# A change to a kernel

A Trainium2 kernel in raw Bass. Each change is traced through the code before it is run; then its result is given, and at the end why.

## The inputs

From the reference program:

~~~python
kernel_name = 'mk_sandwich_d2_jaxref_r8_67a172'
~~~

The reference program's inputs, by name, type and shape:

~~~text
L0_attn_x: float32 [16, 256, 128]
L0_attn_wq: float32 [128, 128]
L0_attn_wkv: float32 [256, 128]
L0_attn_wo: float32 [128, 128]
L0_attn_gamma: float32 [128]
L0_attn_beta: float32 [128]
L0_ffn_in_proj_w: float32 [384, 128]
L0_ffn_in_proj_b: float32 [384]
L0_ffn_out_w: float32 [128, 128]
L0_ffn_out_b: float32 [128]
L0_ffn_ln1_g: float32 [128]
L0_ffn_ln1_b: float32 [128]
L0_ffn_router_w: float32 [8, 128]
L0_ffn_router_b: float32 [8]
L0_ffn_w1: float32 [8, 128, 128]
L0_ffn_b1: float32 [8, 128]
L0_ffn_w2: float32 [8, 128, 128]
L0_ffn_b2: float32 [8, 128]
L0_ffn_ln2_g: float32 [128]
L0_ffn_ln2_b: float32 [128]
L1_attn_ln_g: float32 [128]
L1_attn_ln_b: float32 [128]
L1_attn_W_in: float32 [128, 256]
L1_attn_conv_w: float32 [128, 1, 4]
L1_attn_conv_b: float32 [128]
L1_attn_dt_w: float32 [128, 128]
L1_attn_dt_b: float32 [128]
L1_attn_B_w: float32 [128, 16]
L1_attn_C_w: float32 [128, 16]
L1_attn_log_A: float32 [128]
L1_attn_D_param: float32 [128]
L1_attn_W_out: float32 [128, 128]
L1_ffn_w1_w: float32 [512, 128]
L1_ffn_w1_s: float32 [512]
L1_ffn_w2_w: float32 [512, 128]
L1_ffn_w2_s: float32 [512]
L1_ffn_h1_w: float32 [512, 512]
L1_ffn_h1_s: float32 [512]
L1_ffn_h2_w: float32 [512, 512]
L1_ffn_h2_s: float32 [512]
L1_ffn_w3_w: float32 [128, 512]
L1_ffn_w3_s: float32 [128]
~~~

## The kernel

This version passes the check below. Parts that the changes do not touch are left out, as marked.

~~~python
from contextlib import ExitStack
import concourse.bass as bass
from concourse import mybir
F32 = mybir.dt.float32
BF16 = mybir.dt.bfloat16
F32R = mybir.dt.float32r
U32 = mybir.dt.uint32
ALU = mybir.AluOpType
ACT = mybir.ActivationFunctionType
AX = mybir.AxisListType
P = 128
D = 128
NB, NT = 16, 256
HD = 8
G = 4
BLK = 32
# ... lines 17 to 21 left out
CH = 8
NCH = NT // CH
HID = 4
# ... lines 25 to 27 left out
LANES = (0, 1)
ITER = NB // 2
PP = {}
for _name, _n in (("bq", 1), ("bk", 1), ("bv", 1), ("b1", NE), ("ln_g", 1), ("ln_b", 1), ("conv_w", 4), ("conv_b", 1),
                  ("dt_b", 1), ("log_A", 1), ("D_param", 1), ("w1_s", HID), ("w2_s", HID), ("h1_s", HID), ("h2_s", HID)):
# ... lines 33 to 35 left out
HALF = CH // 2
PAIR = NCH * CH
WIDE, BC_AT = HALF * 8 * CH, HALF * 8 * (CH + HALF)
class Chain:
    def __init__(self, eng, sem):
        self.eng, self.sem, self.count = eng, sem, 0
    def clear(self):
        self.eng.sem_clear(self.sem)
        self.count = 0
    def link(self, ins):
        self.count += 1
        ins.then_inc(self.sem, 1)
        self.eng.wait_ge(self.sem, self.count)
def pipelined(eng, step, ahead, behind, tiles, turn=2, straight=False):
# ... lines 50 to 55 left out
    lo, hi = behind, tiles - ahead
    turns = (hi - lo) // turn
    for n in range(-ahead, lo):
        one(n)
    with eng.Fori(0, turns) as i:
        for k in range(turn):
            step(i * turn + (lo + k), (lo + k) % turn, lambda d: True)
    for n in range(lo + turn * turns, tiles + behind):
# ... lines 64 to 66 left out
class LayerNorm:
    def __init__(self, name, k, sb, sem, lanes=2):
# ... lines 69 to 74 left out
        self.mv_ready = sem(f"{name}_mv_ready")
        self.rstd_ready = sem(f"{name}_rstd_ready")
    def stats(self, dve, chain, src, l):
        for b in range(self.k):
            last = dve.bn_stats(self.st[l][:, b, :], src(b))
# ... lines 80 to 82 left out
        last.then_inc(self.mv_ready, 1)
    def rstd(self, pool, chain, eps, half, l, n):
        pool.wait_ge(self.mv_ready, n)
        chain.link(pool.tensor_tensor(self.ve[l][:, :], self.mv[l][:, :, 1], eps[:, 0:self.k], ALU.add))
        pool.tensor_tensor(self.rs[l][:, :], self.ve[l][:, :], half[:, 0:self.k], ALU.pow).then_inc(self.rstd_ready, 1)
    def rstd_and_shift(self, pool, chain, eps, half, minus, l, n):
        pool.wait_ge(self.mv_ready, n)
        chain.link(pool.tensor_tensor(self.ve[l][:, :], self.mv[l][:, :, 1], eps[:, 0:self.k], ALU.add))
        chain.link(pool.tensor_tensor(self.rs[l][:, :], self.ve[l][:, :], half[:, 0:self.k], ALU.pow))
        chain.link(pool.tensor_tensor(self.nm[l][:, :], self.mv[l][:, :, 0], self.rs[l][:, :], ALU.mult))
        pool.tensor_tensor(self.nm[l][:, :], self.nm[l][:, :], minus[:, 0:self.k], ALU.mult).then_inc(self.rstd_ready, 1)
    def apply_act(self, act, out, src, l, n):
        act.wait_ge(self.rstd_ready, n)
        for b in range(self.k):
            last = act.activation(out(b), src(b), ACT.Identity, bias=self.nm[l][:, b:b + 1], scale=self.rs[l][:, b:b + 1])
        return last
    def apply(self, dve, out, src, l, n, scale=None):
        rs = self.rs if scale is None else scale
        dve.wait_ge(self.rstd_ready, n)
        for b in range(self.k):
            last = dve.tensor_scalar(out(b), src(b), self.mv[l][:, b, 0:1], rs[l][:, b:b + 1],
                                     ALU.subtract, ALU.mult)
        return last
def build(nc, a, out):
    with ExitStack() as ctx:
# ... lines 108 to 111 left out
        ps = ctx.enter_context(nc.psum_tensor("ps", [P, 8, 512], F32))
# ... lines 113 to 129 left out
        ones = sb("ones", [P, P])
# ... lines 131 to 133 left out
        w_m1 = sb("w_m1", [P, HID * D])
        w_m2 = sb("w_m2", [P, HID * D])
        w_h1 = sb("w_h1", [P, HID, HID * D])
        w_h2 = sb("w_h2", [P, HID, HID * D])
# ... lines 138 to 141 left out
        hid = sb("hid", [P, HID, 4 * P])
        ctx.close()
        ctx = outer
        h0_h, h0_l = (sb(n, [P, HID, 4 * P], F32R) for n in ("h0_h", "h0_l"))
        w_m3 = sb("w_m3", [P, HID, D])
        w3_s = sb("w3_s", [P, HID, D])
# ... lines 148 to 215 left out
        a_ln1, a_ln2, a_ln3, b_ln0, b_ln1, b_ln2, b_ln3 = (
            LayerNorm(n, 2, sb, lambda m: outer.enter_context(nc.semaphore(m)))
# ... lines 218 to 220 left out
        wm_h, wm_l = (sb(n, [P, 2, HID * D], F32R) for n in ("wm_h", "wm_l"))
        wh_h, wh_l = (sb(n, [P, 2, HID, HID * D], F32R) for n in ("wh_h", "wh_l"))
        new = lambda m: outer.enter_context(nc.semaphore(m))
        c_ve, c_rs = ([sb(f"{n}{k}", [P, 2, 2]) for k in range(4)] for n in ("c_ve", "c_rs"))
        c_ln1, c_ln2 = (LayerNorm(n, 2, sb, new, 4) for n in ("c_ln1", "c_ln2"))
# ... lines 226 to 230 left out
        prod = [sb(f"prod{l}", [P, HALF * 8 * (CH + HALF)]) for l in LANES]
# ... lines 232 to 237 left out
        term = [sb(f"term{l}", [P, HALF * NCH * (CH + HALF)]) for l in LANES]
# ... lines 239 to 244 left out
        h1_h, h1_l = (sb(n, [P, HID, 4 * P], F32R) for n in ("h1_h", "h1_l"))
# ... lines 246 to 254 left out
        hid_behind = sb("hid_behind", [P, HID, 4 * P])
# ... lines 256 to 258 left out
        for w, whole in ((0, w_h1), (1, w_h2)):
            last_weights += [(wh_h[:, w, m, :], wh_l[:, w, m, :], whole[:, m, :]) for m in range(HID)]
# ... lines 261 to 273 left out
        SEMS = """a_xn a_t_ps a_xh a_xl b_xh b_xl a_qk_ps a_v_ps a_qT a_hbd a_vbd a_s_ps a_tau a_m_ps a_msgT a_y_ps
            a_y a_zn a_z a_o a_x a_stored b_xn b_xb b_t_ps b_qk_ps b_v_ps b_kT b_hbd b_vT b_vbd b_s_ps b_sm b_ex
            b_pT b_m_ps b_ctx b_ctxt_ps b_msgT b_y b_y_ps b_zn b_h b_ht_ps b_hT b_hTl b_l_ps b_lg b_le b_hot b_hott_ps b_hotT b_on b_z b_o
            b_x c_xn_ c_t_ps c_xT_ c_in_ps c_zs_ c_xs_ c_dt_ps c_b_ps c_c_ps c_zb_ c_sp_
            c_dt_ c_dec c_bcT c_prod c_g1_ps c_term c_ys c_xd c_cbd c_wall c_wt_ps c_u c_yi1 c_bbd c_xr c_br_ps c_wendT c_st_ps
            c_hs c_hct_ps c_hcT c_yi_ps c_y c_out_ps c_o_ c_x d_xn_ d_t_ps d_xh d_xl d_y_ps d_yr d_o_ d_x d_stored""".split()
        S = {n: sem(n) for n in SEMS}
# ... lines 281 to 286 stand in the diff
        def msg_ps(b):
            return ps[:, b, 0:2 * G * (BLK + 4)].rearrange("p (k g c) -> p k g c", k=2, c=BLK + 4)
        m_gu_ps, m_gate, m_raw, m_high, m_h0, m_h1_ps, m_h1_high, m_h1, m_h2_ps, m_h2, m_split, m_low = (
            sem(n) for n in ("m_gu_ps", "m_gate", "m_raw", "m_high", "m_h0", "m_h1_ps", "m_h1_high", "m_h1", "m_h2_ps",
                             "m_h2", "m_split", "m_low"))
        def up_bank(b, m):
            if (b, m) in TAIL_UP:
                return TAIL_UP[b, m]
            return 6
        def hidden_bank(b, w, m):
# ... lines 297 to 308 stand in the diff
            return HE if n < -1 else 0
        def nth(b, m):
            return HID * b + m + 1
        x1 = nc.dram_tensor("x1", (NB, NT, D), F32, kind="Internal").ap()
        by_seq = lambda t: t.rearrange("b (h p) d -> (b h) p d", p=P)
        by_step = lambda t: t.rearrange("b (k s) d -> k s b d", s=8)
        def xblk(t, i, c):
            return t[:, bass.ds(i + c, 1), :].rearrange("p o d -> p (o d)")
        def heads(g):
            return slice(BLK * g, BLK * g + BLK)
        def pair_bank(t):
            return BR if t == 0 else BC
        def bank(l, b, lo=0, hi=512):
            return ps[:, 4 * l + b, lo:hi]
        block = ctx.enter_context(nc.Block())
        @block.sync
        def _(sp):
# ... lines 326 to 332 left out
            def weights(part):
                for dst, name in loads[part]:
                    sp.dma_start(dst, a[name]).then_inc(w_loaded[part], 16)
            def load_step(src):
                def issue(i, l):
                    for b in range(2):
                        sp.dma_start(xblk(xB, i * 4, 2 * l + b),
                                     by_step(src)[bass.ds(i * 4 + 2 * l + b, 1)].rearrange("o s b d -> (o s) b d")
# ... lines 341 to 362 left out
        def _(pool):
# ... lines 364 to 366 left out
            pool.memset(ones[:, :], 1.0).then_inc(fill_done, 1)
# ... lines 368 to 372 left out
            def scale_shift(l, n, ready, src, tmp, dst, g, b, done):
                pool.wait_ge(ready, n)
                chain.link(pool.tensor_tensor(tmp[l][:, :, :], src[l][:, :, :], row(g), ALU.mult))
                pool.tensor_tensor(dst[l][:, :, :], tmp[l][:, :, :], row(b), ALU.add).then_inc(done, 1)
# ... lines 377 to 395 left out
            def step_b(n, q, have):
# ... lines 397 to 400 left out
                if have(2):
                    b_ln1.rstd(pool, chain, eps, half, l, n + 3)
                    pool.wait_ge(S["b_zn"], n + 3)
                    chain.link(pool.tensor_tensor(t_zn[l][:, :, :], t_zn[l][:, :, :], row(3), ALU.mult))
# ... lines 405 to 420 left out
            pool.tensor_tensor(w_conv[:, :, :], w_conv[:, :, :], w_in[:, 0:D].unsqueeze(1).to_broadcast([P, 4, D]),
                               ALU.mult).then_inc(zero_ready, 1)
            def low_parts(i):
                hi, lo, w = last_weights[i]
                pool.wait_ge(m_split, i + 1)
                pool.tensor_tensor(lo, w, hi.bitcast(F32), ALU.subtract).then_inc(m_low, 1)
            def shifted(l, s0, width):
                src = bcT[l][:, :]
                return bass.AP(tensor=src.tensor, offset=src.offset + CH - HALF + 1,
                               ap=[list(src.ap[0]), [1, HALF], [CH, 8], [1, width]])
            def products(t):
                l = t % 2
                pool.wait_ge(S["c_bcT"], t + 1)
                if t >= 2:
                    pool.wait_ge(S["c_g1_ps"], 2 * t - 2)
                c_t = bcT[l][:, CH + 8 * CH:CH + 2 * 8 * CH].rearrange("p (c t) -> p c t", t=CH)
                wide = prod[l][:, 0:HALF * 8 * CH].rearrange("p (s c t) -> p s c t", s=HALF, t=CH)
                thin = prod[l][:, HALF * 8 * CH:HALF * 8 * (CH + HALF)].rearrange("p (s c t) -> p s c t", s=HALF, t=HALF)
                pool.tensor_tensor(wide, c_t.unsqueeze(1).to_broadcast([P, HALF, 8, CH]), shifted(l, HALF, CH), ALU.mult)
                pool.tensor_tensor(thin, c_t[:, :, HALF:CH].unsqueeze(1).to_broadcast([P, HALF, 8, HALF]),
                                   shifted(l, 0, HALF), ALU.mult).then_inc(S["c_prod"], 1)
            def scales(t):
                m = t % 4
                pool.wait_ge(c_ln1.mv_ready, t + 1)
                var = c_ln1.mv[m][:, :, 1]
                pool.tensor_tensor(c_ve[m][:, 0, :], var, eps[:, 0:2], ALU.add)
                chain.link(pool.tensor_tensor(c_ve[m][:, 1, :], var, eps1[:, :], ALU.mult))
                chain.link(pool.tensor_tensor(c_ve[m][:, 1, :], c_ve[m][:, 1, :], eps2[:, :], ALU.add))
                chain.link(pool.tensor_tensor(flat3(c_rs[m][:, :, :]), flat3(c_ve[m][:, :, :]), half[:, :], ALU.pow))
                chain.link(pool.tensor_tensor(c_ln1.nm[m][:, :], c_ln1.mv[m][:, :, 0], c_rs[m][:, 0, :], ALU.mult))
                pool.tensor_tensor(c_ln1.nm[m][:, :], c_ln1.nm[m][:, :], minus[:, 0:2], ALU.mult
                                   ).then_inc(c_ln1.rstd_ready, 1)
            def sums(t):
                l = t % 2
                pool.wait_ge(S["c_term"], 2 * t + 2)
                wide = term[l][:, 0:HALF * PAIR].rearrange("p (s c t) -> p s c t", s=HALF, t=CH)
                thin = term[l][:, HALF * PAIR:].rearrange("p (s c t) -> p s c t", s=HALF, t=HALF)
                y = wide[:, HALF - 1]
                for j in range(1, HALF):
                    chain.link(pool.tensor_tensor(y[:, :, j:CH], y[:, :, j:CH], wide[:, HALF - 1 - j, :, j:CH], ALU.add))
                for j in range(HALF, CH):
                    chain.link(pool.tensor_tensor(y[:, :, j:CH], y[:, :, j:CH], thin[:, CH - 1 - j, :, j - HALF:HALF],
                                                  ALU.add))
            def skips(t):
                l = t % 2
                pool.wait_ge(S["c_xd"], t + 1)
                y = term[l][:, (HALF - 1) * PAIR:HALF * PAIR]
# ... lines 468 to 480 left out
            def step_c(n, have):
                chain.clear()
                entering, leaving = block_of(n, 4), block_of(n, 7)
                if n == 0:
                    products(1)
                if have(-2):
                    c_ln2.rstd_and_shift(pool, chain, eps, half, minus, (n - 2) % 4, n - 1)
                if entering is not None:
                    input_scale(entering)
# ... lines 490 to 506 left out
            def tail():
                chain.clear()
                output_scale(LAST - 2)
                c_ln2.rstd_and_shift(pool, chain, eps, half, minus, (NB - 1) % 4, NB)
                stored(NB - 1)
                input_scale(LAST)
                for b in (LAST - 2, LAST - 1, LAST):
                    if b > LAST - 2:
# ... lines 515 to 535 left out
        def _(act):
# ... lines 537 to 539 left out
            for dst, name in loads["a"]:
                act.dma_start(dst, a[name]).then_inc(w_loaded["a"], 16)
            def four_heads(l, b, done, bias=None):
                src = ps[:, b, 0:NT].rearrange("p (j s) -> p j s", s=BLK)
                for h in range(4):
                    if bias is None:
                        last = act.activation(hbd[l][:, :, h, :], src, ACT.Copy, scale=headmask[:, h:h + 1])
                    else:
                        last = act.activation(hbd[l][:, :, h, :], src, ACT.Identity, bias=bias[:, h:h + 1],
# ... lines 549 to 649 left out
            def in_and_out(t):
# ... lines 651 to 654 left out
                act.activation(bcT[l][:, CH:], ps[:, pair_bank(t), BC_AT:512], ACT.Copy).then_inc(S["c_bcT"], 1)
# ... lines 656 to 665 left out
            def transposed_input(t):
# ... lines 667 to 671 left out
                src = ps[:, IN, 0:NT].rearrange("p (k t s) -> p k s t", k=2, t=CH)
                act.activation(c_xT[l][:, :, 3:3 + CH].rearrange("p (k s) t -> p k s t", k=2), src, ACT.Identity,
                               bias=vec("ln_b"), scale=vec("ln_g"))
                act.activation(c_xT[l][:, NB:NCH, 0:3], src[:, 0, :, CH - 3:CH], ACT.Identity, bias=vec("ln_b"),
# ... lines 676 to 689 left out
            def chunk_weights(t):
                act.wait_ge(S["c_wt_ps"], t + 1)
                act.activation(flat3(wendT[t % 2][:, :, :]), ps[:, STATE, 0:NT], ACT.Copy).then_inc(S["c_wendT"], 1)
# ... lines 693 to 699 left out
            def decays(t):
                l = t % 2
                act.wait_ge(S["c_dt_"], t + 1)
                act.activation(dec[l][:, 0, :, :].rearrange("p c t -> p (c t)"), dt[l][:, :], ACT.Exp, scale=negA[:, :])
                act.activation(dec[l][:, 1, :, :].rearrange("p c t -> p (c t)"), cdt[l][:, :], ACT.Exp,
                               scale=negA[:, :]).then_inc(S["c_dec"], 1)
            def output_norm(t):
                m = t % 4
                c_ln2.apply_act(act, lambda b: c_r[m][:, b, :], lambda b: c_r[m][:, b, :], m, t + 1
# ... lines 709 to 712 left out
            def fill(n, place):
# ... lines 714 to 727 left out
                if place == 1 and n == NB - 1:
                    decays(0)
            def weight_heads(n):
# ... lines 731 to 733 left out
                for hi, lo, w in last_weights[2 * n:2 * n + 2]:
                    act.activation(hi, w, ACT.Copy).then_inc(m_split, 1)
# ... lines 736 to 740 left out
            def gated(b, m):
                act.wait_ge(m_gu_ps, nth(b, m))
                act.activation(gate[m % 2][:, :], ps[:, up_bank(b, m), :], ACT.Silu, scale=vec("w1_s", m)).then_inc(m_gate, 1)
            def high0(b, m):
                if b == 0 and m == 0:
                    act.wait_ge(m_low, 2 + HID)
                act.wait_ge(m_raw, nth(b, m))
                act.activation(h0_h[:, m, :], raw[m % 2][:, :], ACT.Copy).then_inc(m_high, 1)
            def hidden1(b, m):
                act.wait_ge(m_h1_ps, nth(b, m))
                if m >= 2:
                    act.wait_ge(m_h1, nth(b, m - 2))
                chain.link(act.activation(raw[m % 2][:, :], ps[:, hidden_bank(b, 0, m), :], ACT.Gelu, scale=vec("h1_s", m)))
# ... lines 754 to 760 stand in the diff
                entering, middle, ending = block_of(n, 4), block_of(n, 5), block_of(n, 6)
                if n == 0:
# ... lines 763 to 768 stand in the diff
                    log_part(n + 1)
                if have(0):
                    skip_path(n)
                if middle is not None:
                    high0(middle, 1)
                    gated(middle, 2)
# ... lines 775 to 780 left out
                if middle is None and have(0):
                    chunk_weights(n)
                if ending is not None:
                    hidden2(ending, 2)
                    hidden2(ending, 3)
                if entering is not None:
                    turned_tokens(entering)
# ... lines 788 to 809 stand in the diff
                    output_norm(n - 2)
                if middle is not None:
                    hidden1(middle, 1)
                if entering is None and have(0):
                    states_out(n)
                if middle is not None:
                    hidden1(middle, 2)
                    hidden1(middle, 3)
                if have(2):
                    in_and_out(n + 2)
                if n < 5:
                    weight_heads(n)
# ... lines 822 to 831 stand in the diff
                hidden1(b, 1)
                turned_tokens(c)
                hidden1(b, 2)
                hidden1(b, 3)
                gated(c, 0)
                gated(c, 1)
                high0(c, 0)
                high0(c, 1)
                for m in range(HID):
                    hidden2(b, m)
                gated(c, 2)
                gated(c, 3)
                high0(c, 2)
                high0(c, 3)
                for m in range(HID):
                    hidden1(c, m)
                for m in range(HID):
# ... lines 849 to 856 left out
        def _(dve):
# ... lines 858 to 860 left out
            def split(dst_h, dst_l, src, done, before):
                dve.tensor_copy(dst_h, src).then_inc(done, 1)
                dve.wait_ge(done, before + 1)
                dve.tensor_tensor(dst_l, src, dst_h.bitcast(F32), ALU.subtract).then_inc(done, 1)
# ... lines 865 to 867 left out
            def values(l, b, done):
                chain.link(dve.transpose(vT[l][:, :], ps[:, b + 2, 0:NT]))
                dve.tensor_tensor(flat3(vbd[l][:, :, :]).rearrange("p (k h c) -> p k h c", h=4, c=HD),
                                  vT[l][:, :].rearrange("p (k c) -> p k c", c=HD).unsqueeze(2).to_broadcast([P, 4 * NBLK, 4, HD]),
                                  vmask[:, :].rearrange("p (h c) -> p h c", c=HD).unsqueeze(1).to_broadcast([P, 4 * NBLK, 4, HD]),
                                  ALU.mult).then_inc(done, 1)
# ... lines 874 to 879 left out
            def step_a(n, l, have):
# ... lines 881 to 899 left out
                if n == -3:
                    split(wa_h[:, :, :], wa_l[:, :, :], wa[:, 0:3, :], split_done, 0)
# ... lines 902 to 907 left out
                if n == 6:
                    dve.wait_ge(w_loaded["b"], W_ALL["b"])
                    split(wf_h[:, :, :], wf_l[:, :, :], wf[:, 0:3, :], split_done, 2)
                if n == 7:
                    split(we_h[:, :, :], we_l[:, :, :], w_e1[:, :, :], split_done, 4)
                if n == 8:
                    for dst, src in ((same[:, :], stage_f[2][:, :]), (negsel[:, :, :], stage_f[3][:, :, :])):
                        dve.tensor_copy(dst, src).then_inc(cast_ready, 1)
                    dve.tensor_scalar(bqm[:, :], headmask[:, :], vec("bq"), None, ALU.mult).then_inc(cast_ready, 1)
# ... lines 917 to 920 left out
            def late_filling(n, q, have):
# ... lines 922 to 953 left out
                dve.tensor_tensor(flat3(t_ctx[o][:, :, :]).rearrange("p (k h c) -> p k h c", h=4, c=HD),
                                  msg[:, :, 0:BLK].rearrange("p k (h c) -> p k h c", c=HD),
                                  rden[o][:, :, :].unsqueeze(3).to_broadcast([P, 2 * G, 4, HD]),
                                  ALU.mult).then_inc(S["b_ctx"], 1)
# ... lines 958 to 973 left out
                dve.tensor_tensor(vden[l][:, :, :, 0:BLK].rearrange("p j g (h c) -> p (j g) h c", c=HD),
# ... lines 975 to 977 left out
                                  ALU.mult).then_inc(S["b_vbd"], 1)
            def step_b(n, q, have):
# ... lines 980 to 1049 left out
                if have(3):
# ... lines 1051 to 1053 left out
                    dve.tensor_tensor(flat3(t_ctx[o][:, :, :]).rearrange("p (k h c) -> p k h c", h=4, c=HD),
                                      msg[:, :, 0:BLK].rearrange("p k (h c) -> p k h c", c=HD),
                                      rden[o][:, :, :].unsqueeze(3).to_broadcast([P, 2 * G, 4, HD]),
                                      ALU.mult).then_inc(S["b_ctx"], 1)
# ... lines 1058 to 1067 left out
                if have(4):
                    dve.tensor_tensor(vden[l][:, :, :, 0:BLK].rearrange("p j g (h c) -> p (j g) h c", c=HD),
# ... lines 1070 to 1072 left out
                                      ALU.mult).then_inc(S["b_vbd"], 1)
# ... lines 1074 to 1076 left out
            dve.tensor_scalar(negA[:, :], expA[:, :], -1.0, None, ALU.mult).then_inc(negA_ready, 1)
# ... lines 1078 to 1080 left out
            def conv_input(t):
                m = t % 4
                dve.wait_ge(c_ln1.rstd_ready, t + 1)
                for b in range(2):
                    last = dve.tensor_scalar(c_xq[t % 2][:, b, :], xblk(xB, 2 * t, b), c_ln1.mv[m][:, b, 0:1],
                                             c_rs[m][:, 1, b:b + 1], ALU.subtract, ALU.mult)
                last.then_inc(S["c_xn_"], 1)
            def decay_products(t):
# ... lines 1089 to 1091 left out
                for j in range(1, CH):
                    ins = dve.tensor_tensor(wall[l][:, :, CH - 1 - j, j:CH], dec[l][:, 0, :, j:CH],
                                            wall[l][:, :, CH - j, j - 1:CH - 1], ALU.mult)
# ... lines 1095 to 1097 left out
            def from_states(t):
                l = t % 2
                dve.wait_ge(S["c_yi_ps"], t + 1)
                dve.tensor_tensor(yi[l][:, :], ps[:, STATE, 0:NT], dec[l][:, 1, :, :].rearrange("p c t -> p (c t)"),
                                  ALU.mult).then_inc(S["c_yi1"], 1)
            def terms(t, k):
                l = t % 2
                if k == 0:
# ... lines 1106 to 1121 stand in the diff
                dve.wait_ge(S["c_yi1"], t + 1)
                chain.link(dve.tensor_tensor(yi[l][:, :], yi[l][:, :], term[l][:, (HALF - 1) * PAIR:HALF * PAIR], ALU.add))
            def gated(t):
                l = t % 2
                dve.wait_ge(S["c_zs_"], t + 1)
                by_chunk = lambda v: v.rearrange("p (k s t) -> p k s t", k=2, t=CH)
                dve.tensor_tensor(ya[l][:, :].rearrange("p (k t s) -> p k s t", k=2, t=CH), by_chunk(yi[l][:, :]),
                                  by_chunk(zs[t % 4][:, :]), ALU.mult).then_inc(S["c_y"], 1)
# ... lines 1130 to 1134 left out
            def outputs_by_chunk(t):
                dve.wait_ge(S["c_c_ps"], t + 1)
                dve.tensor_tensor(cbd[t % 2][:, :], ps[:, DT, NT:2 * NT], cmask[:, :], ALU.mult).then_inc(S["c_cbd"], 1)
            def summed_steps(t):
                l = t % 2
                dve.tensor_tensor_scan(cdt[l][:, :], first[:, :], dt[l][:, :], 0.0, ALU.mult, ALU.add
                                       ).then_inc(S["c_dt_"], 1)
            def statistics(t):
                dve.wait_ge(S["b_x"], t + 1)
                c_ln1.stats(dve, chain, lambda b: xblk(xB, 2 * t, b), t % 4)
            def weighted_input(t):
                l = t % 2
                dve.tensor_tensor(wall[l][:, :, CH - 1, :], dt[l][:, :].rearrange("p (c t) -> p c t", t=CH),
                                  xs[l][:, :].rearrange("p (c t) -> p c t", t=CH), ALU.mult).then_inc(S["c_u"], 1)
            def decay(t, k):
                return dec[t % 2][:, 1, NB * k:NB * k + NB, CH - 1].unsqueeze(1).to_broadcast([P, DS, NB])
            def carried(t):
# ... lines 1152 to 1155 left out
                chain.link(dve.tensor_tensor(hd[:, :, :], hc[t % 2][:, :, 0:NB], decay(t, 0), ALU.mult))
            def states(t):
# ... lines 1158 to 1161 left out
                chain.link(dve.tensor_tensor(hd[:, :, :], hc[l][:, :, NB:NCH], decay(t, 1), ALU.mult))
# ... lines 1163 to 1170 left out
            def inputs_by_chunk(t):
                dve.wait_ge(S["c_br_ps"], t + 1)
                dve.tensor_tensor(flat3(bbd[t % 2][:, :, :]), ps[:, BR, :], bmask[:, :, :, :].rearrange("p k n c -> p (k n c)"),
                                  ALU.mult).then_inc(S["c_bbd"], 1)
            def fill(n):
                if n == NB - 1:
# ... lines 1177 to 1179 left out
                    summed_steps(0)
                    weighted_input(0)
                    inputs_by_chunk(0)
# ... lines 1183 to 1191 left out
            def raised(b, m):
                dve.wait_ge(m_gate, nth(b, m))
                if m >= 2:
                    dve.wait_ge(m_h0, nth(b, m - 2))
                elif b >= 1:
                    dve.wait_ge(m_h1, nth(b - 1, m + 2))
                dve.scalar_tensor_tensor(out=raw[m % 2][:, :], in0=ps[:, up_bank(b, m) + 1, :], scalar=vec("w2_s", m),
                                         in1=gate[m % 2][:, :], op0=ALU.mult, op1=ALU.mult).then_inc(m_raw, 1)
            def low0(b, m):
                if b == 0 and m == 0:
                    dve.wait_ge(m_low, 2 + 2 * HID)
                dve.wait_ge(m_high, nth(b, m))
                dve.tensor_tensor(h0_l[:, m, :], raw[m % 2][:, :], h0_h[:, m, :].bitcast(F32), ALU.subtract).then_inc(m_h0, 1)
            def low1(b, m):
                dve.wait_ge(m_h1_high, nth(b, m))
                dve.tensor_tensor(h1_l[:, m, :], raw[m % 2][:, :], h1_h[:, m, :].bitcast(F32), ALU.subtract).then_inc(m_h1, 1)
            def scaled(b):
# ... lines 1209 to 1211 left out
                dve.tensor_tensor(flat3(d_y[:, :, :]), ps[:, last_bank(b), :], flat3(w3_s[:, :, :]), ALU.mult
                                  ).then_inc(S["d_yr"], 1)
            def tokens_out(b):
                dve.wait_ge(S["d_yr"], b + 1)
# ... lines 1216 to 1218 left out
            def step_c(n, have):
                chain.clear()
                entering, middle, ending, leaving = (block_of(n, k) for k in (4, 5, 6, 7))
                if entering is not None:
                    tokens_in(entering)
# ... lines 1224 to 1232 left out
                if have(0):
                    decay_products(n)
                if have(-1):
                    from_states(n - 1)
                if middle is not None:
                    low0(middle, 0)
                    low0(middle, 1)
# ... lines 1240 to 1245 stand in the diff
                    tokens_normed(entering)
                if have(1):
                    outputs_by_chunk(n + 1)
                if middle is not None:
                    low0(middle, 2)
                    if have(1):
                        summed_steps(n + 1)
                    raised(middle, 3)
                if have(0):
# ... lines 1255 to 1280 stand in the diff
                if have(-1):
                    c_ln2.stats(dve, chain, lambda b: c_r[(n - 1) % 4][:, b, :], (n - 1) % 4)
                if ending is not None:
                    scaled(ending)
                if middle is not None:
                    low1(middle, 0)
                    low1(middle, 1)
            def tail():
                chain.clear()
                b, c = LAST - 1, LAST
# ... lines 1291 to 1316 left out
                for m in range(HID):
# ... lines 1318 to 1322 left out
            for n in range(-6, NB + 1):
# ... lines 1324 to 1326 left out
                if NB - 5 <= n < NB - 1:
                    statistics(n - (NB - 5))
# ... lines 1329 to 1332 left out
        def _(pe):
            pe.wait_ge(w_loaded["a"], W_ALL["a"])
            pe.wait_ge(cast_ready, 2)
            def turn(b, src, k, ready, n, done):
                pe.wait_ge(ready, n)
                for c in range(k):
                    last = pe.transpose(ps[:, b, P * c:P * c + P], src[:, c, :], ident[:, :])
                last.then_inc(done, 1)
            def product(dst, a_h, a_l, b_h, b_l, start):
                pe.matmul(dst, a_h, b_h, start=start, stop=True, skip_group_check=True)
                pe.matmul(dst, a_l, b_h, start=False, stop=True, skip_group_check=True)
                return pe.matmul(dst, a_h, b_l, start=False, stop=True, skip_group_check=True)
# ... lines 1345 to 1349 left out
            def score(l, dst, g, j, w):
                return pe.matmul(dst, hbd[l][heads(g), j, :, :].rearrange("p h s -> p (h s)"),
                                 mov[l][heads(g), BLK * j:BLK * j + w], start=False, stop=True, skip_group_check=True)
            def out_tokens(b, src, w, done):
                for c in range(2):
                    last = pe.matmul(ps[:, b, P * c:P * c + P], src[:, P * c:P * c + P], w, start=True, stop=True)
                last.then_inc(done, 1)
            def step_a(n, l, have):
                o = 1 - l
                if have(0):
# ... lines 1360 to 1364 left out
                    for g in range(G):
                        pe.matmul(bank(l, g, 0, NBLK * SPAN), rep[heads(g), :], band[heads(g), :], start=True, stop=True)
# ... lines 1367 to 1379 left out
                if have(0):
                    pe.wait_ge(S["a_tau"], n * 2 + 2)
                    for j in range(NBLK):
                        w = SPAN if j < NBLK - 1 else BLK
                        for g in range(G):
                            last = pe.matmul(ps[heads(g), 4 * l, BLK * j:BLK * j + w], vbd[l][:, j, heads(g)],
# ... lines 1386 to 1405 left out
            def scores(n, l):
# ... lines 1407 to 1409 left out
                for g in range(G):
                    pe.matmul(ps[:, g, 0:NT], rep[heads(g), :], same[heads(g), :], start=True, stop=True)
# ... lines 1412 to 1415 left out
            def messages(n, l, b=LATE):
                pe.wait_ge(S["b_pT"], n + 1)
                pe.wait_ge(S["b_vbd"], n + 1)
                for k in range(2):
                    for g in range(G):
                        for j in range(4):
                            last = pe.matmul(msg_ps(b)[heads(j), k, g, :],
# ... lines 1423 to 1465 left out
            def step_b(n, q, have):
# ... lines 1467 to 1539 left out
                if have(3):
                    if have(1):
                        pe.wait_ge(S["b_hotT"], n + 2)
                    elif have(2):
# ... lines 1544 to 1554 left out
            def in_and_out(t):
# ... lines 1556 to 1559 left out
                for k, w in ((0, w_b), (1, w_c)):
                    for g in range(4):
                        last = pe.matmul(ps[heads(g), pair_bank(t), BC_AT + 64 * k:BC_AT + 64 * k + 64], w[:, :], xs[l][:, 64 * g:64 * g + 64],
                                         start=True, stop=True)
                last.then_inc(S["c_b_ps"], 1)
            def step_size(t):
                if t >= 3:
                    pe.wait_ge(c_ln2.mv_ready, t - 2)
# ... lines 1568 to 1598 left out
            def chunk_weights(t):
                pe.wait_ge(S["c_wall"], t + 1)
                if t >= 1:
                    pe.wait_ge(S["c_yi1"], t)
                for c in range(2):
                    last = pe.transpose(ps[:, STATE, P * c:P * c + P],
                                        wall[t % 2][:, 16 * c:16 * c + 16, :, CH - 1].rearrange("p c s -> p (c s)"), ident[:, :])
                last.then_inc(S["c_wt_ps"], 1)
            def inputs_by_chunk(t):
                pe.wait_ge(*((S["c_bbd"], t) if t >= 1 else (S["c_bcT"], 1)))
                if t >= 8 and t % 2 == 0:
                    pe.wait_ge(S["d_yr"], t // 2 - 3)
                for c in range(2):
                    last = pe.matmul(ps[:, BR, NT * c:NT * c + NT], xs[t % 2][:, P * c:P * c + P], flat3(w_bR[:, :, :]),
                                     start=True, stop=True)
                last.then_inc(S["c_br_ps"], 1)
            def chunk_states(t):
# ... lines 1616 to 1618 left out
                for c in range(2):
                    dst = ps[:, STATE, :].rearrange("p (n c) -> p n c", c=NCH)[:, :, 16 * c:16 * c + 16]
                    last = pe.matmul(dst, wendT[l][:, c, :], bbd[l][:, c, :].rearrange("p (n c) -> p n c", c=16),
                                     start=True, stop=True)
                last.then_inc(S["c_st_ps"], 1)
            def projected(t):
                pe.wait_ge(S["c_y"], t + 1)
                if t + 2 < NB:
                    pe.wait_ge(S["c_cbd"], t + 3)
# ... lines 1628 to 1643 stand in the diff
                    last = pe.transpose(ps[:, STATE, P * g:P * g + P],
                                        flat3(hc[t % 2][:, :, :]).rearrange("p (m g) -> p g m", g=4)[:, g, :], ident[:, :])
                last.then_inc(S["c_hct_ps"], 1)
            def fill(n, place):
                if place == 0 and n == NB - 3:
                    turned_input(0)
                if place == 1 and n == NB - 3:
# ... lines 1651 to 1655 left out
                if place == 1 and n == NB - 2:
                    outputs_by_chunk(0)
                    convolved(1)
                    inputs_by_chunk(0)
            def gate_and_up(b, m):
                if m == 0:
                    if b == 0:
                        pe.wait_ge(m_low, 2)
# ... lines 1664 to 1671 stand in the diff
                for w in range(2):
                    last = product(ps[:, up_bank(b, m) + w, :], wm_h[:, w, cols], wm_l[:, w, cols], d_xh[:, :], d_xl[:, :], True)
                last.then_inc(m_gu_ps, 1)
            def hidden(b, w, m):
                src_h, src_l, ready, done = ((h0_h, h0_l, m_h0, m_h1_ps), (h1_h, h1_l, m_h1, m_h2_ps))[w]
                if m == 0:
                    if b == 0:
                        pe.wait_ge(m_low, 2 + HID * (w + 1))
                    pe.wait_ge(ready, nth(b, HID - 1))
                elif m >= 2 and b < LAST - 1:
                    pe.wait_ge((m_h1_high, m_h2)[w], nth(b, m - 2))
                for k in range(HID):
                    last = product(ps[:, hidden_bank(b, w, m), :], wh_h[:, w, k, P * m:P * m + P],
                                   wh_l[:, w, k, P * m:P * m + P], src_h[:, k, :], src_l[:, k, :], k == 0)
                last.then_inc(done, 1)
            def last_product(b):
# ... lines 1688 to 1694 stand in the diff
                                         start=(k == 0), stop=(k == HID - 1))
                last.then_inc(S["d_y_ps"], 1)
            def tokens_turned(b):
                if 1 <= b < LAST:
                    pe.wait_ge(m_h2, nth(b - 1, HID - 2))
                turn(turned_bank(b), d_xn, 4, S["d_xn_"], b + 1, S["d_t_ps"])
            def step_c(n, have):
                entering, middle, ending = block_of(n, 4), block_of(n, 5), block_of(n, 6)
                if have(1):
                    in_and_out(n + 1)
                    step_size(n + 1)
                if have(2):
                    turned_input(n + 2)
                if have(-1):
# ... lines 1709 to 1723 stand in the diff
                if ending is not None:
                    hidden(ending, 1, 1)
                if have(0):
                    chunk_weights(n)
                if middle is None and have(1):
                    inputs_by_chunk(n + 1)
                if ending is not None:
# ... lines 1731 to 1736 stand in the diff
                    hidden(middle, 0, 0)
                if have(-1):
                    projected(n - 1)
                if ending is not None:
                    hidden(ending, 1, 3)
                if entering is not None:
                    tokens_turned(entering)
                if middle is None and have(1):
                    pairs(n + 1, 0)
                if middle is not None:
                    hidden(middle, 0, 1)
                if have(0):
                    turned_states(n)
                if middle is not None:
                    hidden(middle, 0, 2)
# ... lines 1752 to 1770 stand in the diff
                gate_and_up(c, 0)
                gate_and_up(c, 1)
                for m in range(HID):
                    hidden(b, 1, m)
                gate_and_up(c, 2)
                gate_and_up(c, 3)
                last_product(b)
                for m in range(HID):
                    hidden(c, 0, m)
                for m in range(HID):
# ... lines 1781 to 1788 left out
def lay_out(inp):
# ... lines 1790 to 1809 left out
    blk = lambda t: t.reshape(HID, P).T
# ... lines 1811 to 1825 left out
    for n, k in (("w_h1", "h1_w"), ("w_h2", "h2_w"), ("w_m3", "w3_w")):
        t = v["L1_ffn_" + k].T
        r[n] = t.reshape(HID, P, t.shape[1]).transpose(1, 0, 2)
    r["w3_s"] = np.broadcast_to(v["L1_ffn_w3_s"][None, None, :], (P, HID, D))
# ... lines 1830 to 1838 left out
    r["c_negsel"] = np.where(e[:, None, None] == e[None, :, None], 0.0, NEG).astype(f) * np.ones((1, 1, P), f)
# ... lines 1840 to 1858 left out
~~~

## The check

Each version is built for the chip and then run in the instruction-level simulator with its race detector on. The run must end, and the outputs must be finite and agree with the reference within bounds. A version can fail by a data race, a semaphore race, a deadlock, NaN or inf, wrong values, a read of memory that it has not written, or a refusal by the build. The simulator fills memory that was never written with NaN and refuses most reads of bytes that still belong to an earlier tile.

## Change 1, to the kernel above

~~~diff
--- before.py
+++ after.py
@@ -281,6 +281,7 @@
         he_ps, he_ready, e_done = (sem(n) for n in ("he_ps", "he_ready", "e_done"))
         IN, DT, BR, STATE, PAIRS, BC = 0, 1, 2, 3, 4, 5
         NDB = 2 * NB // 4
+        WHOLE = 4
         LAST = NDB - 1
         b_sum_read, split_done = sem("b_sum_read"), sem("split_done")
         LATE, HE, ACC = 4, 5, 7
@@ -297,12 +298,12 @@
             if b >= LAST - 1:
                 return TAIL_HIDDEN[b - LAST + 1][w][m]
             return 6 + m % 2
-        TAIL_UP = {(LAST - 1, 2): 4, (LAST - 1, 3): 2, (LAST, 0): 2, (LAST, 1): 4, (LAST, 2): 2, (LAST, 3): 4}
-        TAIL_HIDDEN = (((6, 7, 0, 1), (6, 7, 0, 1)), ((7, 0, 1, 2), (3, 4, 5, 7)))
+        TAIL_UP = {(LAST - 1, 1): 4, (LAST - 1, 2): 0, (LAST, 0): 2, (LAST, 1): 6, (LAST, 2): 2, (LAST, 3): 6}
+        TAIL_HIDDEN = (((4, 5, 0, 1), (4, 5, 0, 1)), ((5, 0, 1, 2), (3, 6, 7, 5)))
         def turned_bank(b):
             return 2 if b == LAST else 6
         def last_bank(b):
-            return {LAST - 1: 6, LAST: 0}.get(b, BR)
+            return {LAST - 1: 4, LAST: 0}.get(b, BR)
         def block_of(n, behind):
             return (n - behind) // 2 if n >= behind and (n - behind) % 2 == 0 and n <= NB else None
         def qkv(n):
@@ -754,7 +755,7 @@
                 act.activation(h1_h[:, m, :], raw[m % 2][:, :], ACT.Copy).then_inc(m_h1_high, 1)
             def hidden2(b, m):
                 act.wait_ge(m_h2_ps, nth(b, m))
-                dst = hid_behind if b >= LAST - 1 else hid
+                dst = hid_behind if b >= LAST - 2 else hid
                 act.activation(dst[:, m, :], ps[:, hidden_bank(b, 1, m), :], ACT.Gelu, scale=vec("h2_s", m)).then_inc(m_h2, 1)
             def step_c(n, have):
                 chain.clear()
@@ -763,6 +764,8 @@
                     in_and_out(1)
                 if have(1):
                     parts_of_step(n + 1)
+                if middle is not None:
+                    high0(middle, 0)
                 if have(2):
                     transposed_input(n + 2)
                 if have(1):
@@ -788,22 +791,23 @@
                 if have(2):
                     silus(n + 2)
                 if middle is not None:
+                    if not have(1) and have(0):
+                        chunk_weights(n)
                     high0(middle, 2)
                     gated(middle, 3)
-                    if have(0):
+                    if have(1):
                         chunk_weights(n)
                     high0(middle, 3)
                 if entering is not None:
                     gated(entering, 0)
+                if have(1):
+                    decays(n + 1)
+                if entering is not None:
                     if have(-2):
                         output_norm(n - 2)
                     if have(0):
                         states_out(n)
                     gated(entering, 1)
-                if have(1):
-                    decays(n + 1)
-                if entering is not None:
-                    high0(entering, 0)
                 if middle is not None:
                     hidden1(middle, 0)
                 if entering is None and have(-2):
@@ -822,10 +826,11 @@
             def tail():
                 chain.clear()
                 b, c = LAST - 1, LAST
+                gated(b, 2)
+                high0(b, 0)
+                high0(b, 1)
+                gated(b, 3)
                 output_norm(NB - 1)
-                high0(b, 1)
-                gated(b, 2)
-                gated(b, 3)
                 high0(b, 2)
                 high0(b, 3)
                 hidden1(b, 0)
@@ -1106,16 +1111,24 @@
                     dve.wait_ge(S["c_wall"], t + 1)
                     if t + 1 < NB:
                         dve.wait_ge(S["c_bcT"], t + 2)
-                dve.wait_ge(S["c_g1_ps"], 2 * t + k + 1)
+                if t < WHOLE:
+                    if k == 1:
+                        return
+                    lo, hi, count = 0, 4, 2
+                    dve.wait_ge(S["c_g1_ps"], 2 * t + 2)
+                else:
+                    lo, hi, count = 2 * k, 2 * k + 2, 1
+                    dve.wait_ge(S["c_g1_ps"], 2 * t + k + 1)
                 w = wall[l][:, :, :, :].rearrange("p c s t -> p s c t")
-                split = lambda v: v.rearrange("p s (g c) t -> p s g c t", g=4)[:, :, 2 * k:2 * k + 2]
+                split = lambda v: v.rearrange("p s (g c) t -> p s g c t", g=4)[:, :, lo:hi]
+                banks = ps[:, PAIRS:PAIRS + hi - lo, :]
                 dve.tensor_tensor(split(term[l][:, 0:HALF * PAIR].rearrange("p (s c t) -> p s c t", s=HALF, t=CH)),
                                   split(w[:, HALF:CH]),
-                                  ps[:, PAIRS:PAIRS + 2, 0:WIDE].rearrange("p g (s c t) -> p s g c t", s=HALF, t=CH), ALU.mult)
+                                  banks[:, :, 0:WIDE].rearrange("p g (s c t) -> p s g c t", s=HALF, t=CH), ALU.mult)
                 dve.tensor_tensor(split(term[l][:, HALF * PAIR:].rearrange("p (s c t) -> p s c t", s=HALF, t=HALF)),
                                   split(w[:, 0:HALF, :, HALF:CH]),
-                                  ps[:, PAIRS:PAIRS + 2, WIDE:BC_AT].rearrange("p g (s c t) -> p s g c t", s=HALF, t=HALF),
-                                  ALU.mult).then_inc(S["c_term"], 1)
+                                  banks[:, :, WIDE:BC_AT].rearrange("p g (s c t) -> p s g c t", s=HALF, t=HALF),
+                                  ALU.mult).then_inc(S["c_term"], count)
             def add_sums(t):
                 l = t % 2
                 dve.wait_ge(S["c_ys"], t + 1)
@@ -1240,6 +1253,8 @@
                     raised(middle, 2)
                 if have(0):
                     terms(n, 0)
+                if n < WHOLE and have(-1):
+                    add_sums(n - 1)
                 if have(1):
                     step_size(n + 1)
                 if entering is not None:
@@ -1255,26 +1270,32 @@
                     terms(n, 1)
                 if middle is not None:
                     low0(middle, 3)
-                elif have(1):
+                elif have(1) and n >= WHOLE:
                     summed_steps(n + 1)
                 if have(-1):
-                    add_sums(n - 1)
+                    if n >= WHOLE:
+                        add_sums(n - 1)
                     gated(n - 1)
+                if n < WHOLE:
+                    summed_steps(n + 1)
+                    statistics(n + 4)
                 if have(1):
                     weighted_input(n + 1)
                 if leaving is not None:
                     output_normed(leaving)
                 if have(0):
                     carried(n)
-                if have(1):
+                if n >= WHOLE and have(1):
                     inputs_by_chunk(n + 1)
                 if have(-1):
                     residual(n - 1)
                 if have(0):
                     states(n)
+                if n < WHOLE:
+                    inputs_by_chunk(n + 1)
                 if entering is not None:
                     tokens_low(entering)
-                if have(4):
+                if n >= WHOLE and have(4):
                     statistics(n + 4)
                 if entering is not None:
                     raised(entering, 0)
@@ -1628,16 +1649,18 @@
                 out_tokens(DT, ya[t % 2], w_out[:, :], S["c_out_ps"])
             def pairs(t, k):
                 l = t % 2
+                if t < WHOLE and k == 1:
+                    return
                 if k == 0:
                     pe.wait_ge(S["c_prod"], t + 1)
                 if t == 0 and k == 0:
                     pe.wait_ge(b_sum_read, NB)
                 else:
                     pe.wait_ge(S["c_term"], 2 * t + k)
-                for g in range(2):
-                    part = heads(2 * k + g)
-                    last = pe.matmul(ps[:, PAIRS + g, 0:BC_AT], ones[part, :], prod[l][part, :], start=True, stop=True)
-                last.then_inc(S["c_g1_ps"], 1)
+                groups = range(4) if t < WHOLE else (2 * k, 2 * k + 1)
+                for i, g in enumerate(groups):
+                    last = pe.matmul(ps[:, PAIRS + i, 0:BC_AT], ones[heads(g), :], prod[l][heads(g), :], start=True, stop=True)
+                last.then_inc(S["c_g1_ps"], len(groups) // 2)
             def turned_states(t):
                 pe.wait_ge(S["c_hs"], t + 1)
                 for g in range(4):
@@ -1664,8 +1687,12 @@
                     pe.wait_ge(S["d_xl"], b + 1)
                     if 1 <= b < LAST:
                         pe.wait_ge(m_h2, nth(b - 1, HID - 1))
-                elif b < LAST - 1 or b == LAST - 1 and m == 1:
+                elif b < LAST - 1:
                     pe.wait_ge(m_raw, nth(b, m - 1))
+                elif b == LAST - 1 and m == 1:
+                    pe.wait_ge(S["c_term"], 2 * NB)
+                elif b == LAST - 1 and m == 3:
+                    pe.wait_ge(m_raw, nth(b, 0))
                 elif b == LAST and m >= 2:
                     pe.wait_ge(m_raw, nth(b, m - 2))
                 cols = slice(P * m, P * m + P)
@@ -1688,7 +1715,7 @@
                 pe.wait_ge(m_h2, nth(b, HID - 1))
                 if b < LAST - 1:
                     pe.wait_ge(S["c_bbd"], min(2 * b + 8, NB))
-                src = hid_behind if b >= LAST - 1 else hid
+                src = hid_behind if b >= LAST - 2 else hid
                 for c in range(4):
                     for k in range(HID):
                         last = pe.matmul(ps[:, last_bank(b), P * c:P * c + P], src[:, k, P * c:P * c + P], w_m3[:, k, :],
@@ -1709,15 +1736,15 @@
                     from_states(n - 1)
                 if ending is not None:
                     hidden(ending, 1, 0)
+                if middle is not None and have(1):
+                    inputs_by_chunk(n + 1)
                 if have(1):
                     outputs_by_chunk(n + 1)
                 if middle is not None:
                     gate_and_up(middle, 2)
                 if have(2):
                     convolved(n + 2)
-                if middle is not None:
-                    if have(1):
-                        inputs_by_chunk(n + 1)
+                if middle is not None and have(1):
                     gate_and_up(middle, 3)
                 if have(0):
                     pairs(n, 1)
@@ -1731,6 +1758,8 @@
                     hidden(ending, 1, 2)
                 if have(0):
                     chunk_states(n)
+                if middle is not None and not have(1):
+                    gate_and_up(middle, 3)
                 if middle is not None:
                     if have(1):
                         pairs(n + 1, 0)
@@ -1752,19 +1781,20 @@
                     hidden(middle, 0, 3)
                 if entering is not None:
                     gate_and_up(entering, 0)
+                if n == NB:
+                    gate_and_up(entering, 1)
+                    pe.wait_ge(c_ln2.mv_ready, NB)
+                    gate_and_up(entering, 2)
+                    gate_and_up(entering, 3)
                 if ending is not None:
                     last_product(ending)
-                if entering is not None:
+                if entering is not None and n < NB:
                     gate_and_up(entering, 1)
             def tail():
                 b, c = LAST - 1, LAST
-                pe.wait_ge(c_ln2.mv_ready, NB)
-                pe.wait_ge(S["c_term"], 2 * NB)
-                pe.wait_ge(S["d_yr"], LAST - 1)
-                for m in range(2, HID):
-                    gate_and_up(b, m)
                 hidden(b, 0, 0)
                 hidden(b, 0, 1)
+                pe.wait_ge(S["d_yr"], LAST - 1)
                 tokens_turned(c)
                 hidden(b, 0, 2)
                 hidden(b, 0, 3)
~~~

### Trace

1. The hunks in order.
- Constants: `WHOLE = 4`; `TAIL_UP`, `TAIL_HIDDEN` and `last_bank` reassign tail banks.
- ACT: `hid_behind` from block 5; `high0(·,0)` moves to the middle step; `chunk_weights` and `decays` move; the tail is reordered.
- DVE: for t<4, `terms` covers four banks in one pass with `c_term` += 2. `add_sums`, `summed_steps`, `statistics` and `inputs_by_chunk` move.
- PE: for t<4, `pairs` writes banks 4 to 7 with `c_g1_ps` += 2. `gate_and_up` waits change, `last_product` reads the other buffer, `inputs_by_chunk` and gate 3 move, and blocks (6,1..3) are issued at n=16.

2. Indices. NB=16, so LAST=7. Entering: n=4→0, n=16→6. Middle: n=5→0, n=15→5. Ending: n=6→0, n=16→5. Blocks 6 and 7 finish in the tails.

3. Do the semaphore counts still agree? `pairs(0,0)` adds `len(groups)//2` = 2, and `terms(0,0)` waits for `2*t+2` = 2 and adds 2 to `c_term`. `pairs(1,0)` waits for 2. At t=3, `c_term` reaches 8. `pairs(4,0)` waits for 8 and adds 1; `pairs(4,1)` waits for 9. At t=15 the total is 32. Pool `sums` waits for 2t+2, and `products` for `c_g1_ps` 2t-2. Both sequences keep their values; both k=1 calls return early together.

4. Shapes. WIDE=256 and BC_AT=384. `ps[:, 4:8, 0:256]` gives p,s=4,g=4,c=8,t=8. The old view had g=2 with the same dims. The wall and term views take `lo:hi` 0:4, 32 chunks. One PSUM input and one SBUF input are legal on DVE. Each matmul stays in one bank, 384 columns. Group g reads partitions 32g and goes to bank 4+g, matching the DVE's g order.

5. Can bank 5's upper columns collide with `terms`? `in_and_out(t+1)` writes 384:512 there and ACT copies them. The DVE waits for `c_bcT` at t+2 before reading, and `pairs(t,0)` waited for the previous `c_term`. That wait covers the bank conflict as well. PE writes are in order.

6. Are banks 6 and 7 free for t<4? Their first feed-forward use is `tokens_turned(0)` at n=4. `pairs(4,0)` at n=3 waits for `c_term` 8, after `terms(3,0)` has read banks 4 to 7. At the start, `pairs(0,0)` waits for `b_sum_read` 16. What layer b last reads in banks 6 and 7, and where that semaphore is raised, are left out. This stays open.

7. Early DVE order, n=0..3. `statistics(4)` at n=0 follows the four earlier ones (n=11..14 give 0..3). It writes mv[0], whose reader `conv_input` stands before it on the DVE and waits for Pool's `rstd_ready`. `summed_steps(n+1)` precedes `weighted_input`, and middle is None until n=5, so it is issued once. `inputs_by_chunk(n+1)` stays inside step n, while the next PE use waits for `c_bbd`.

8. Does early `add_sums(n-1)` close a cycle? It waits for `c_ys` n, which needs Pool `sums(n-1)` (`c_term` 2n, met a step before) and `skips(n-1)`. `yi` comes from `from_states(n-1)`, earlier in the DVE step. Pool's exact order is left out; no printed Pool wait needs later DVE work of step n. ACT `decays(n+1)` waits for `c_dt_`; the DVE work before that needs `c_bcT` n+2, copied by ACT in step n-1, so no cycle appears in the printed lines.

9. `decays` before `output_norm` and `gated(entering,1)` at even n≥4: `summed_steps(n+1)` follows `terms(n,1)`, which needs only PE pairs. It overwrites dec[(n+1)%2] only after `c_dt_`, behind `states(n-1)` and `from_states(n-1)`. Closed.

10. n=15. PE gate (5,3) now follows `chunk_states(15)`. ACT does `chunk_weights(15)` before `high0(5,2)` and `gated(5,3)`, so `c_wendT` arrives. `pairs(15,1)` needs `c_term` 31, and `terms(15,0)` stands before `raised(5,3)`. No cycle. For odd n≤13, gate 3 still precedes `chunk_weights` on both engines. PE `inputs_by_chunk(n+1)`, moved up, keeps its waits; at t=8 `d_yr` 1 comes from step 6.

11. n=16. (6,0) takes banks 6,7 after `m_h2` of block 5. (6,1) takes 4,5 after `c_term` 32. Then PE waits for `c_ln2.mv_ready` 16 and writes (6,2) into 0,1, which are IN and DT. The residual's read of DT and the ACT reads of IN feed those statistics. (6,3) takes 6,7 after `m_raw` 25, behind `raised(6,0)`. Can PE starve the DVE? `stats(15)` stands before `scaled(5)`, and `projected(15)` was issued earlier, so `last_product(5)` is not needed for the wait.

12. ACT's tail starts with `gated(b,2)`, overwriting gate[0] before `high0(b,0)`. Does `raised(6,0)` still read gate[0]? `gated(6,2)` waits for `m_gu_ps` 27, issued after `mv_ready` 16, and `raised(entering, 0)` stands before `c_ln2.stats` on the strict-FIFO DVE. The wait covers it. `gated(6,3)` overwrites gate[1] behind `high0(b,1)`, hence behind `raised(6,1)`.

13. `output_norm(15)` now follows `high0(6,1)` and `gated(6,3)`. A cycle would need the DVE tail to wait for the finished step 15 before `raised(6,1)`. Those lines are left out. PE turns block 7 only after `hidden(6,0,1)`, which itself needs all of `m_h0` for block 6; that makes such an order unlikely.

14. Tail banks.
- `hidden(6,0,·)` goes to 4,5,0,1 after `m_h0` 28, so every up result is read.
- `tokens_turned(7)` uses bank 2 after `d_yr` 6. (7,0) uses 2,3 and (7,1) uses 6,7, freed by `m_h0` 28.
- `hidden(6,1,·)` reuses 4,5,0,1 after `m_h1` 28. (7,2) and (7,3) wait for `m_raw` of (7,0) and (7,1).
- `last_product(6)` writes bank 4 after `m_h2` 28. `hidden(7,0,·)` takes 5,0,1,2 and never touches 4.
- `hidden(7,1,·)` takes 3,6,7,5, all read by then; `last_product(7)` takes 0 after `m_h2` 32.
All clear.

15. `hid_behind` for block 5: writer and reader switch together. `hidden2(6,0)` overwrites it only after `m_h2_ps` 25, from a matmul behind `last_product(5)` on PE, whose matmuls complete in order according to the Trainium skill's TensorE page. Whether that allocation overlays a layer-c buffer live at n=16 is left out.

16. Weighing. No printed line shows a fault. The riskiest new access is the PE write of banks 6 and 7 by `pairs(0,0)`, guarded by `pe.wait_ge(b_sum_read, NB)`, whose producer is unseen. Next comes the storage of `hid_behind`, then the DVE tail order. The n=16 gate reuse is closed by `pe.wait_ge(c_ln2.mv_ready, NB)`. The forecast is a pass, with a race as the likeliest alternative.

Verdict before the run: it passes the check (chance of passing: 71 in 100).

### Result

The version passed the check. It also gave the right result on a Trainium2 chip.

## Why change 1 passed

A near version deadlocked:

~~~text
DeadlockException: Deadlock detected!
simulate(): machine quiescent with 58 timeline(s) still parked — deadlock:
  core 0 I-13146: parked on SemWait { wait: SyncWait { sync_type: semaphore, id: 219, ant_name: Some("c_wendT"), wait_mode: sem_ge_imm, wait_value: Some(16), wait_reg: None }, receive_overhead_ns: 29 }
  core 0 I-1372
~~~

From that version to this one:

~~~diff
--- before.py
+++ after.py
@@ -792,7 +792,9 @@
                     silus(n + 2)
                 if middle is not None:
+                    if not have(1) and have(0):
+                        chunk_weights(n)
                     high0(middle, 2)
                     gated(middle, 3)
-                    if have(0):
+                    if have(1):
                         chunk_weights(n)
                     high0(middle, 3)
~~~

The place most likely to break is n=15, where `middle` is block 5 and `have(1)` is false. PE now issues `gate_and_up(middle, 3)` only after `chunk_states(n)`.

The new ACT lines `if not have(1) and have(0): chunk_weights(n)` come before `high0(middle, 2)` and `gated(middle, 3)`. The sixteenth `c_wendT` increment therefore does not depend on the delayed gate product.

In the near version, ACT ran `gated(middle, 3)` first. It waited for `m_gu_ps` 24, which the product behind PE's `chunk_states(15)` would raise. ACT's `chunk_weights(15)`, which raises `c_wendT` to 16, stood behind that wait.

The message shows I-13146 parked on `c_wendT` at 16. It names no engine, and the wait in `chunk_states` is in left-out lines, so PE at `chunk_states(15)` is the likely owner. The differing lines fit exactly.

In the kernel before the change, PE placed gate 3 ahead of `pairs(n, 1)` and `chunk_states(n)`, so ACT's old order was harmless. At odd n up to 13, both engines still take gate 3 first.

The deciding rule comes from the code: each engine's in-order stream must not hold an increment behind a wait that depends on it. This version also gave the right result on the chip.

The trace in hindsight. The forecast was right. Step 10 decided it: it places `chunk_weights(15)` on ACT before `gated(5,3)`, although it does not write out the opposite cycle.

The recounts hold: `c_term` 31 for `pairs(15,1)`, `m_gu_ps` 27 for (6,2), `m_raw` 25 for (6,3).

Steps 6, 7, 8, 11, 13 and 15 rest partly on left-out lines: the producer of `b_sum_read`, the order of the fill code, Pool's order, the reads of DT and IN, DVE's tail and the storage of `hid_behind`. Step 10 also relies on the unseen wait in `chunk_states`. The pass shows no deadlock and no reported race at these places in the simulator. The chip result shows right values there, but does not prove the absence of every race.

To carry over. When a product is delayed behind another engine's result for one loop trip, check that the other engine issues that result before it waits for the product, especially on the last trip, where a `have` condition changes the order.
